# A change to a kernel

A Trainium2 kernel in Tile for eight cores. Each change is traced through the code before it is run; then its result is given, and at the end why.

## The kernel

This version passes the check below.

~~~python
from contextlib import ExitStack, contextmanager
import numpy as np
import ml_dtypes
from concourse import mybir
import concourse.bass as bass
F32 = mybir.dt.float32
BF = mybir.dt.bfloat16
AF = mybir.ActivationFunctionType
OP = mybir.AluOpType
AX = mybir.AxisListType
MAGIC = 12582912.0
ALL = ("core_a", "core_b", "hbm")
def input_shard_spec():
    return {
        "x": (ALL, None, None),
        "ctx_1024": (ALL, None, None),
        "L0_ffn_w_gate_up": (ALL, None),
        "L0_ffn_w_down": (ALL, None),
    }
def bc(ap, shape):
    return ap.to_broadcast(shape)
def kernel(tc, ins, outs):
    nc = tc.nc
    V, S, G, T = nc.vector, nc.scalar, nc.gpsimd, nc.tensor
    out = outs[0]
    idx = np.arange(128)
    p16 = idx % 16
    same = (idx[:, None] // 16) == (idx[None, :] // 16)
    trim = np.ones((128, 64), np.float32)
    trim[:, 0:16] = p16[:, None] <= np.arange(16)[None, :]
    cen = (p16[:, None] == np.arange(16)[None, :]) - 1.0 / 16
    selg = np.zeros((128, 128), np.float32)
    selg[idx // 16, idx] = 1.0
    onec = np.zeros((128, 31), np.float32)
    onec[:, 15] = 1.0
    table = np.concatenate([np.eye(128), same, trim, cen, selg, onec], axis=1).astype(ml_dtypes.bfloat16)
    ctab = nc.inline_tensor(table, name="ctab")
    etab = nc.inline_tensor(np.eye(128).astype(np.float32), name="etab")
    with tc.tile_pool(name="w", bufs=1) as W, tc.tile_pool(name="ps", bufs=1, space=bass.MemoryType.PSUM) as P:
        def sb(shape, dt=F32, name=None):
            return W.tile(shape, dt, name=name)
        _n = [0]
        def ps(dt=F32, n=512, parts=128, tag="g"):
            _n[0] += 1
            return P.tile([parts, n], dt, name=f"{tag}{_n[0]}", tag=tag, bufs={"g": 4, "x": 2}[tag])
        S.preload_act_table_set("natural_log_exp_and_others")
        kp = lambda nm: ins[nm][:, :].rearrange("(k p) n -> p k n", p=128)
        x_sb = sb([128, 256], BF, "x_sb")
        nc.sync.dma_start(out=x_sb[:], in_=ins["x"][:, :, :].rearrange("b t f -> (b t) f"))
        ct = sb([128, 495], BF, "ct")
        nc.scalar.dma_start(out=ct[:], in_=ctab[:, :])
        ident, bdmask, trimask, cenm = ct[:, 0:128], ct[:, 128:256], ct[:, 256:320], ct[:, 320:336]
        selg, onec = ct[0:8, 336:464], ct[:, 464:495]
        wk = sb([128, 2, 256], BF, "wk")
        nc.sync.dma_start(out=wk[:], in_=kp("L0_attn_Wk"))
        wbeta = sb([128, 2, 16], BF, "wbeta")
        nc.gpsimd.dma_start(out=wbeta[:], in_=kp("L0_attn_Wbeta"))
        wv = sb([128, 2, 256], BF, "wv")
        nc.scalar.dma_start(out=wv[:], in_=kp("L0_attn_Wv"))
        lnt = sb([128, 2, 2], BF, "lnt")
        hb = lambda nm: ins[nm][:, :].rearrange("(h g) e -> (g e) h", h=2)
        nc.gpsimd.dma_start(out=lnt[:, 0, :], in_=hb("L0_attn_ln_w"))
        nc.gpsimd.dma_start(out=lnt[:, 1, :], in_=hb("L0_attn_ln_b"))
        wq = sb([128, 2, 256], BF, "wq")
        nc.sync.dma_start(out=wq[:], in_=kp("L0_attn_Wq"))
        lnn = sb([8, 2, 16], BF, "lnn")
        nc.gpsimd.dma_start(out=lnn[:], in_=ins["L0_attn_ln_w"][:, :].rearrange("(h g) e -> g h e", h=2))
        wg1 = sb([128, 2, 16], BF, "wg1")
        nc.gpsimd.dma_start(out=wg1[:], in_=kp("L0_attn_Wg1"))
        wg2 = sb([16, 256], BF, "wg2")
        nc.gpsimd.dma_start(out=wg2[:], in_=ins["L0_attn_Wg2"][:, :])
        ctx_sb = sb([128, 128], BF, "ctx_sb")
        nc.sync.dma_start(out=ctx_sb[:], in_=ins["ctx_1024"][:, :, :].rearrange("b t f -> (b t) f"))
        xwk = sb([128, 2048], BF, "xwk")
        nc.sync.dma_start(out=xwk[:], in_=ins["L0_xattn_Wk"][:, :])
        gq = sb([128, 1], BF, "gq")
        nc.gpsimd.dma_start(out=gq[:], in_=ins["L0_xattn_gq"][:].rearrange("(p o) -> p o", o=1))
        gk = sb([128, 1], BF, "gk")
        nc.gpsimd.dma_start(out=gk[:], in_=ins["L0_xattn_gk"][:].rearrange("(p o) -> p o", o=1))
        nw = sb([128, 2], BF, "nw")
        nc.gpsimd.dma_start(out=nw[:], in_=ins["L0_attn_norm_w"][:].rearrange("(j r) -> r j", j=2))
        w1 = sb([88, 2, 256], BF, "w1")
        nc.sync.dma_start(out=w1[:], in_=ins["L0_ffn_w_gate_up"][:, :].rearrange("(i p) n -> p i n", p=88))
        w2 = sb([32, 704], BF, "w2")
        nc.sync.dma_start(out=w2[:], in_=ins["L0_ffn_w_down"][:, :])
        xwv = sb([128, 2048], BF, "xwv")
        nc.sync.dma_start(out=xwv[:], in_=ins["L0_xattn_Wv"][:, :])
        woa = sb([128, 2, 256], BF, "woa")
        nc.sync.dma_start(out=woa[:], in_=kp("L0_attn_Wo"))
        xwo = sb([128, 16, 256], BF, "xwo")
        nc.sync.dma_start(out=xwo[:], in_=ins["L0_xattn_Wo"][:, :].rearrange("(h p) n -> p h n", p=128))
        xwq = sb([128, 2, 2048], BF, "xwq")
        nc.sync.dma_start(out=xwq[:], in_=kp("L0_xattn_Wq"))
        eyef = sb([128, 128], F32, "eyef")
        nc.sync.dma_start(out=eyef[:], in_=etab[:, :])
        def const(val, nm, dt=F32):
            t = sb([128, 1], dt, nm)
            G.memset(t[:], val)
            return t
        eps6 = const(1e-6, "eps6")
        eps5 = const(1e-5, "eps5")
        ones = const(1.0, "ones", BF)
        nmag = const(-MAGIC, "nmag")
        nl128 = const(-float(np.log(128.0)), "nl128")
        ln2 = const(float(np.log(2.0)), "ln2")
        def rsqrt(outap, inap, scale, eps, tmp):
            S.activation(tmp, inap, AF.Ln, bias=eps, scale=scale)
            return S.activation(outap, tmp, AF.Exp, scale=-0.5)
        def sigmoid(outap, inap, clampt, bias=0.0):
            V.tensor_scalar(clampt, inap, -1.0, 40.0, OP.mult, OP.min)
            S.activation(clampt, clampt, AF.Exp)
            S.activation(clampt, clampt, AF.Ln, bias=1.0)
            return S.activation(outap, clampt, AF.Exp, scale=-1.0, bias=bias)
        H2 = lambda ap, fh: ap.rearrange("p (c f x) -> p c f x", c=4, f=2)[:, :, fh, :]
        xT = sb([128, 2, 128], BF, "xT")
        pt = ps(BF, 1024)
        for k in range(2):
            T.transpose(pt[:, 128 * k:128 * k + 128], x_sb[:, 128 * k:128 * k + 128], ident)
        for k in range(2):
            V.tensor_copy(xT[:, k, :].rearrange("p (c b t) -> p b c t", c=4, b=2),
                          pt[:, 128 * k:128 * k + 128].rearrange("p (b c t) -> p b c t", b=2, c=4))
        lnf = sb([128, 2, 2], F32, "lnf")
        G.tensor_copy(lnf[:], lnt[:])
        nlw = sb([128, 2], F32, "nlw")
        G.tensor_scalar(nlw[:], lnf[:, 0, :], -1.0, 0.0, OP.mult, OP.add)
        def proj(p, off, lhs):
            for fh in range(2):
                for k in range(2):
                    T.matmul(H2(p[:, off:off + 256], fh), lhs(k, fh), xT[:, k, :], start=k == 0, stop=k == 1)
        pK, pQB = ps(), ps()
        proj(pK, 0, lambda k, fh: wk[:, k, 128 * fh:128 * fh + 128])
        wbr = sb([128, 2, 256], BF, "wbr")
        G.tensor_copy(wbr[:].rearrange("p k (h e) -> p (k h) e", e=16), bc(wbeta[:].rearrange("p k h -> p (k h)").unsqueeze(2), [128, 32, 16]))
        proj(pK, 256, lambda k, fh: wv[:, k, 128 * fh:128 * fh + 128])
        proj(pQB, 256, lambda k, fh: wbr[:, k, 128 * fh:128 * fh + 128])
        proj(pQB, 0, lambda k, fh: wq[:, k, 128 * fh:128 * fh + 128])
        ksq = sb([128, 256], BF, "ksq")
        S.activation(ksq[:], pK[:, 0:256], AF.Square)
        pks = ps()
        T.matmul(pks[:, 0:256], bdmask, ksq[:], start=True, stop=True)
        ktl = sb([128, 256], F32, "ktl")
        rk = sb([128, 256], F32, "rk")
        rsqrt(rk[:], pks[:, 0:256], 1.0, eps6[:], ktl[:])
        t1 = sb([128, 256], F32, "t1")
        for fh in range(2):
            V.tensor_scalar(H2(t1[:], fh), H2(pK[:, 256:512], fh), lnf[:, 1, fh:fh + 1], nlw[:, fh:fh + 1], OP.subtract, OP.mult)
        kTn = sb([128, 256], BF, "kTn")
        V.tensor_tensor(out=kTn[:], in0=pK[:, 0:256], in1=rk[:], op=OP.mult)
        t0 = sb([128, 256], BF, "t0")
        for fh in range(2):
            V.scalar_tensor_tensor(out=H2(t0[:], fh), in0=H2(kTn[:], fh), scalar=lnf[:, 0, fh:fh + 1], in1=H2(t1[:], fh), op0=OP.mult, op1=OP.add)
        eta = sb([128, 256], F32, "eta")
        sigmoid(eta[:], pQB[:, 256:512], eta[:], bias=ln2[:])
        kTe = sb([128, 256], BF, "kTe")
        V.scalar_tensor_tensor(out=kTe[:], in0=kTn[:], scalar=-1.0, in1=eta[:], op0=OP.mult, op1=OP.mult)
        def expand(eng, dst, src):
            return eng.tensor_tensor(out=dst[:].rearrange("p f (g d) -> p f g d", g=8),
                                     in0=bc(src.rearrange("p (f d) -> p f d", f=4).unsqueeze(2), [128, 4, 8, 16]),
                                     in1=bc(bdmask.rearrange("p (g d) -> p g d", g=8).unsqueeze(1), [128, 4, 8, 16]), op=OP.mult)
        bd = lambda nm: [sb([128, 4, 128], BF, f"{nm}{c}") for c in range(4)]
        t0b, keb, knb, vb = bd("t0b"), bd("keb"), bd("knb"), bd("vb")
        C = lambda t, c: t[:, 64 * c:64 * c + 64]
        ch = [sb([128, 3, 64], F32, f"ch{c}") for c in range(4)]
        pw2n = ps()
        T.matmul(pw2n[:, 0:32], selg, lnn[:].rearrange("p h e -> p (h e)"), start=True, stop=True)
        lw2 = sb([128, 64], F32, "lw2")
        S.activation(lw2[:].rearrange("p (h b e) -> p h b e", h=2, b=2),
                     bc(pw2n[:, 0:32].rearrange("p (h e) -> p h e", h=2).unsqueeze(2), [128, 2, 2, 16]), AF.Square)
        for c in range(1, 4):
            G.tensor_copy(ch[c][:, 0, :], lw2[:])
        pC = ps()
        pQ = P.tile([128, 4, 64], F32, name="pQ", tag="q", bufs=1)
        akk = {}
        def make_c(c, eng):
            expand(eng, t0b[c], C(t0, c))
            for f in range(4):
                T.matmul(pC[:, 64 * c + 16 * f:64 * c + 16 * f + 16], t0b[c][:, f, :], cenm, start=True, stop=True)
        def make_a(c1, c):
            pa = ps()
            for f in range(4):
                T.matmul(pa[:, 128 * f:128 * f + 128], keb[c1][:, f, :], knb[c][:, f, :], start=True, stop=True)
            akk[c1, c] = sb([128, 4, 128], BF, f"akk{c1}{c}")
            return S.copy(akk[c1, c][:].rearrange("p f x -> p (f x)"), pa[:])
        v4 = [sb([128, 64], BF, f"v{c}") for c in range(4)]
        make_c(0, V)
        marks = [{} for _ in range(4)]
        V.tensor_scalar(v4[0][:], pC[:, 0:64], float(1e-6 ** -0.5), None, OP.mult)
        expand(V, knb[1], C(kTn, 1))
        expand(V, keb[0], C(kTe, 0))
        make_a(0, 1)
        make_c(1, V)
        marks[0]["v"] = V.tensor_copy(ch[1][:, 1, :], pC[:, 64:128])
        expand(V, keb[1], C(kTe, 1))
        expand(V, knb[2], C(kTn, 2))
        expand(G, t0b[2], C(t0, 2))
        expand(G, t0b[3], C(t0, 3))
        expand(V, knb[3], C(kTn, 3))
        expand(V, keb[2], C(kTe, 2))
        marks[0]["s"] = make_a(0, 2)
        for c in (2, 3):
            for f in range(4):
                marks[0]["t"] = T.matmul(pC[:, 64 * c + 16 * f:64 * c + 16 * f + 16], t0b[c][:, f, :], cenm, start=True, stop=True)
            V.tensor_copy(ch[c][:, 1, :], pC[:, 64 * c:64 * c + 64])
        def fe(ap):
            return ap.rearrange("p (f e) -> p f e", f=4)
        def b16(ap):
            return bc(ap.unsqueeze(2), [128, 4, 16])
        def chunk(c):
            mk = marks[c]
            kh = P.tile([128, 64], F32, name=f"kh{c}", tag="kh", bufs=1)
            for f in range(4):
                for c1 in range(c):
                    mk["t"] = T.matmul(kh[:, 16 * f:16 * f + 16], akk[c1, c][:, f, :], v4[c1][:, 16 * f:16 * f + 16], start=c1 == 0, stop=c1 == c - 1)
            pb = sb([128, 4, 64], F32, f"pb{c}")
            S.activation(pb[:, 0, :], kh[:], AF.Square)
            V.tensor_tensor(out=pb[:, 1:3, :], in0=bc(kh[:].unsqueeze(1), [128, 2, 64]), in1=ch[c][:, 0:2, :], op=OP.mult)
            s1 = sb([128, 4], F32, f"s1{c}")
            V.tensor_reduce(out=s1[:], in_=fe(pb[:, 0, :]), op=OP.add, axis=AX.X)
            lt = sb([128, 4], F32, f"lt{c}")
            rR = sb([128, 2, 4], F32, f"rR{c}")
            S.activation(lt[:], s1[:], AF.Ln, bias=eps6[:], scale=1.0 / 16)
            S.activation(rR[:, 1, :], lt[:], AF.Exp, scale=-1.0)
            mk["s"] = S.activation(rR[:, 0, :], lt[:], AF.Exp, scale=-0.5)
            V.tensor_tensor(out=pb[:, 3, :], in0=pb[:, 0, :], in1=ch[c][:, 0, :], op=OP.mult)
            s3 = sb([128, 3, 4], F32, f"s3{c}")
            V.tensor_reduce(out=s3[:].rearrange("p k f -> p (k f)"), in_=pb[:, 1:4, :].rearrange("p k (f e) -> p (k f) e", f=4),
                            op=OP.add, axis=AX.X)
            V.scalar_tensor_tensor(out=fe(ch[c][:, 2, :]), in0=b16(s3[:, 0, :]), scalar=-1.0 / 16, in1=fe(pb[:, 1, :]), op0=OP.mult, op1=OP.add)
            wt = sb([128, 2, 4], F32, f"wt{c}")
            wz = sb([128, 4], F32, f"wz{c}")
            pz = sb([128, 2, 64], F32, f"pz{c}")
            V.scalar_tensor_tensor(out=wt[:], in0=s3[:, 1:3, :], scalar=1.0 / 16, in1=rR[:], op0=OP.mult, op1=OP.mult)
            V.tensor_tensor(out=pz[:].rearrange("p k (f e) -> p k f e", f=4), in0=ch[c][:, 1:3, :].rearrange("p k (f e) -> p k f e", f=4),
                            in1=bc(rR[:].unsqueeze(3), [128, 2, 4, 16]), op=OP.mult)
            V.tensor_tensor(out=wz[:], in0=wt[:, 0, :], in1=wt[:, 1, :], op=OP.add)
            V.tensor_tensor(out=pz[:, 0, :], in0=pz[:, 0, :], in1=pz[:, 1, :], op=OP.add)
            V.tensor_tensor(out=wz[:], in0=wz[:], in1=rR[:, 1, :], op=OP.mult)
            V.tensor_tensor(out=fe(pz[:, 1, :]), in0=fe(kh[:]), in1=b16(wz[:]), op=OP.mult)
            mk["v"] = V.tensor_tensor(out=v4[c][:], in0=pz[:, 0, :], in1=pz[:, 1, :], op=OP.subtract)
        aq = [sb([128, 4, 4 - c, 16], BF, f"aq{c}") for c in range(4)]
        def make_q(c):
            n = 4 - c
            pa = ps()
            pav = pa[:, 0:64 * n].rearrange("p (f x) -> p f x", f=4)
            for f in range(4):
                T.matmul(pav[:, f, :], keb[c][:, f, :], qTn[:].rearrange("p (c f t) -> p c f t", c=4, f=4)[:, c:4, f, :], start=True, stop=True)
            V.tensor_tensor(out=aq[c][:].rearrange("p f c t -> p f (c t)"), in0=pav, in1=bc(trimask[:, 0:16 * n].unsqueeze(1), [128, 4, 16 * n]), op=OP.mult)
        def add_q(c, eng):
            expand(eng, vb[c], v4[c][:])
            for f in range(4):
                T.matmul(pQ[:, c:4, 16 * f:16 * f + 16], vb[c][:, f, :], aq[c][:, f, :, :],
                         start=(c == 0 and f == 0), stop=True, skip_group_check=True)
        chunk(1)
        make_a(1, 2)
        chunk(2)
        make_a(0, 3)
        make_a(1, 3)
        make_a(2, 3)
        chunk(3)
        @contextmanager
        def after(c, eng="vst"):
            with ExitStack() as st:
                for e in eng:
                    st.enter_context(tc.issue_after(marks[c][e].ins))
                yield
        with after(0, "vs"):
            sigq = sb([128, 256], F32, "sigq")
            sigmoid(sigq[:], pQB[:, 0:256], sigq[:])
            qTn = sb([128, 256], BF, "qTn")
            V.tensor_tensor(out=qTn[:], in0=sigq[:], in1=pQB[:, 0:256], op=OP.mult)
            pg1 = ps()
            for k in range(2):
                T.matmul(pg1[0:16, 0:128], wg1[:, k, :], xT[:, k, :], start=k == 0, stop=k == 1)
            g1T = sb([16, 128], BF, "g1T")
            V.tensor_copy(g1T[:], pg1[0:16, 0:128])
            pg = ps()
            for fh in range(2):
                T.matmul(H2(pg[:, 0:256], fh), wg2[:, 128 * fh:128 * fh + 128], g1T[:], start=True, stop=True)
            sig = sb([128, 256], F32, "sig")
            sigmoid(sig[:], pg[:, 0:256], sig[:])
            wsig = sb([128, 256], F32, "wsig")
            qbs = sb([128, 256], F32, "qbs")
            for fh in range(2):
                G.tensor_scalar(H2(wsig[:], fh), H2(sig[:], fh), lnf[:, 0, fh:fh + 1], 0.0, OP.mult, OP.add)
                V.scalar_tensor_tensor(out=H2(qbs[:], fh), in0=H2(qTn[:], fh), scalar=lnf[:, 1, fh:fh + 1], in1=H2(sig[:], fh), op0=OP.add, op1=OP.mult)
        for c in range(3):
            make_q(c)
            add_q(c, V)
        expand(G, keb[3], C(kTe, 3))
        make_q(3)
        add_q(3, V)
        def qdq(wt, parts, tiles, n, nm):
            am = sb([parts, tiles], F32, nm + "am")
            V.tensor_reduce(out=am[:], in_=wt, op=OP.max, axis=AX.X, apply_absolute_value=True)
            sc = sb([parts, tiles], F32, nm + "sc")
            V.tensor_scalar(sc[:], am[:], 1.0 / 127.0, 1e-8, OP.mult, OP.max)
            iv = sb([parts, tiles], F32, nm + "iv")
            V.reciprocal(iv[:], sc[:])
            qq = sb([parts, tiles, n], F32, nm + "qq")
            o = sb([parts, tiles, n], BF, nm + "o")
            for i in range(tiles):
                G.tensor_scalar(qq[:, i, :], wt[:, i, :], iv[:, i:i + 1], MAGIC, OP.mult, OP.add)
                V.tensor_scalar(o[:, i, :], qq[:, i, :], MAGIC, sc[:, i:i + 1], OP.subtract, OP.mult)
            return o
        with after(1):
            w1q = qdq(w1[:], 88, 2, 256, "w1")
            w2q = qdq(w2[:].unsqueeze(1), 32, 1, 704, "w2")
            pay = sb([128, 550], BF, "pay")
            G.memset(pay[64:128, 512:544], 0.0)
            pw = ps(BF, 1024, tag="x")
            for k in range(2):
                for i in range(2):
                    T.transpose(pw[:, 176 * k + 88 * i:176 * k + 88 * i + 88], w1q[:, i, 128 * k:128 * k + 128], ident[0:88, 0:88])
            V.tensor_copy(pay[:, 0:352], pw[:, 0:352])
            pw2 = ps(BF, 1024, tag="x")
            for i in range(6):
                n = 128 if i < 5 else 64
                T.transpose(pw2[0:n, 32 * i:32 * i + 32], w2q[:, 0, 128 * i:128 * i + n], ident[0:32, 0:32])
            V.tensor_copy(pay[:, 352:512], pw2[:, 0:160])
            V.tensor_copy(pay[0:64, 512:544], pw2[0:64, 160:192])
            with nc.allow_low_precision(reason="column means of the quantised weights"):
                V.tensor_reduce(out=pay[:, 544:550], in_=pay[:, 352:544].rearrange("p (i o) -> p i o", i=6), op=OP.add, axis=AX.X)
        wall = sb([128, 8, 550], BF, "wall")
        with tc.collective(replica_groups=[list(range(8))], shared_outs=[wall[:]], sems=1) as cc:
            (recv,) = cc.sems
            cc.remote_dma_broadcast_einops(wall[:], pay[:], remote_sem=recv, repeat="R p f -> S p R f")
            cc.wait_inc(recv, 16, acquire=[wall[:]])
        wms = sb([128, 6], F32, "wms")
        V.tensor_reduce(out=wms[:], in_=wall[:, :, 544:550].rearrange("p r i -> p i r"), op=OP.add, axis=AX.X)
        wmb = sb([128, 6], BF, "wmb")
        V.tensor_scalar(wmb[:], wms[:], 1.0 / 256, None, OP.mult)
        with after(0):
            cT = sb([128, 128], BF, "cT")
            pc = ps(BF, 1024, tag="x")
            T.transpose(pc[:, 0:128], ctx_sb[:], ident)
            V.tensor_copy(cT[:], pc[:, 0:128])
            gqk = sb([128, 1], F32, "gqk")
            G.tensor_tensor(out=gqk[:], in0=gq[:], in1=gk[:], op=OP.mult)
            kTr = sb([128, 16, 128], BF, "kTr")
            xsq = sb([128, 16, 128], BF, "xsq")
            kTx = sb([128, 16, 128], BF, "kTx")
            vT = sb([128, 16, 128], BF, "vT")
            vwo = sb([128, 2, 8, 257], BF, "vwo")
            hs = lambda t, g: t[:, 4 * g:4 * g + 4, :].rearrange("p h x -> p (h x)")
            for g in range(4):
                pk = ps(tag="x")
                for i in range(4):
                    h = 4 * g + i
                    T.matmul(pk[:, 128 * i:128 * i + 128], xwk[:, 128 * h:128 * h + 128], cT[:], start=True, stop=True)
                S.copy(hs(kTr, g), pk[:])
                G.tensor_tensor(out=hs(xsq, g), in0=hs(kTr, g), in1=hs(kTr, g), op=OP.mult)
        with after(1):
            for g in range(4):
                pv = ps(tag="x")
                for i in range(4):
                    h = 4 * g + i
                    T.matmul(pv[:, 128 * i:128 * i + 128], xwv[:, 128 * h:128 * h + 128], cT[:], start=True, stop=True)
                S.copy(hs(vT, g), pv[:])
            pks2 = ps(tag="x")
            for h in range(16):
                T.matmul(pks2[0:16, 0:128], onec[:, 15 - h:31 - h], xsq[:, h, :], start=h == 0, stop=h == 15)
            xtl = sb([16, 128], F32, "xtl")
            xrr = sb([16, 128], F32, "xrr")
            rsqrt(xrr[:], pks2[0:16, 0:128], 1.0 / 128, eps5[0:16, :], xtl[:])
            xrh = sb([16, 2, 128], BF, "xrh")
            V.tensor_copy(xrh[:, 0, :], xrr[:])
            V.tensor_tensor(out=xrh[:, 1, :], in0=xrr[:], in1=xrh[:, 0, :], op=OP.subtract)
        id16 = sb([16, 16, 128], BF, "id16")
        G.tensor_copy(id16[:], bc(ident[0:16, 0:16].unsqueeze(2), [16, 16, 128]))
        V.tensor_scalar(gqk[:], gqk[:], float(1.0 / np.sqrt(128.0)), None, OP.mult)
        for g in range(4):
            with after(1 + g // 2):
                pk = ps(tag="x")
                for i in range(4):
                    for e in range(2):
                        T.matmul(pk[:, 128 * i:128 * i + 128], id16[:, 4 * g + i, :], xrh[:, e, :], start=e == 0, stop=e == 1)
                V.scalar_tensor_tensor(out=hs(kTx, g), in0=hs(kTr, g), scalar=gqk[:], in1=pk[:], op0=OP.mult, op1=OP.mult)
        wom = sb([128, 16], F32, "wom")
        womb = sb([128, 16], BF, "womb")
        wf = sb([128, 16, 128], F32, "wf")
        G.tensor_tensor(out=wf[:], in0=xwo[:, :, 0:128], in1=xwo[:, :, 128:256], op=OP.add)
        for n in (64, 32, 16, 8, 4, 2):
            G.tensor_tensor(out=wf[:, :, 0:n], in0=wf[:, :, 0:n], in1=wf[:, :, n:2 * n], op=OP.add)
        G.tensor_tensor(out=wom[:], in0=wf[:, :, 0], in1=wf[:, :, 1], op=OP.add)
        G.tensor_scalar(womb[:], wom[:], 1.0 / 256, 0.0, OP.mult, OP.add)
        with after(2):
            for hp in range(8):
                pv = ps(tag="x")
                for b in range(2):
                    for i in range(2):
                        T.matmul(pv[64 * i:64 * i + 64, 256 * b:256 * b + 256], vT[:, 2 * hp + i, 64 * b:64 * b + 64], xwo[:, 2 * hp + i, :], start=True, stop=True)
                (S.copy if hp % 2 == 0 else V.tensor_copy)(vwo[:, :, hp, 0:256], pv[:].rearrange("p (b n) -> p b n", b=2))
            pm = ps(tag="x")
            for hp in range(8):
                for b in range(2):
                    for i in range(2):
                        T.matmul(pm[64 * i:64 * i + 64, 8 * b + hp:8 * b + hp + 1], vT[:, 2 * hp + i, 64 * b:64 * b + 64], womb[:, 2 * hp + i:2 * hp + i + 1], start=True, stop=True)
            V.tensor_copy(vwo[:, :, :, 256], pm[:, 0:16].rearrange("p (b h) -> p b h", b=2))
        with after(1, 'vs'):
            nwf = sb([128, 2], F32, "nwf")
            V.tensor_copy(nwf[:], nw[:])
            wop = sb([128, 2, 257], BF, "wop")
            wsum = sb([128, 2], F32, "wsum")
            for j in range(2):
                S.activation(wop[:, j, 0:256], woa[:, j, :], AF.Copy, scale=nwf[:, j:j + 1], accum_out=wsum[:, j:j + 1])
            V.tensor_scalar(wop[:, :, 256], wsum[:], 1.0 / 256, None, OP.mult)
            xc = sb([128, 256], F32, "xc")
            xst = sb([128, 6], F32, "xst")
            V.bn_stats(out=xst[:], in_=x_sb[:])
            xmv = sb([128, 2], F32, "xmv")
            V.bn_aggr(out=xmv[:], in_=xst[:])
            V.tensor_scalar(xc[:], x_sb[:], xmv[:, 0:1], None, OP.subtract)
        og = sb([128, 256], F32, "og")
        sqb = sb([128, 2, 256], BF, "sqb")
        tr = sb([128, 4, 256], F32, "tr")
        ogT = sb([128, 2, 2, 4, 16], BF, "ogT")
        for lo, hi in ((0, 3), (3, 4)):
            n = hi - lo
            cs = slice(64 * lo, 64 * hi)
            pQf = pQ[:, lo:hi, :].rearrange("p c x -> p (c x)")
            S.activation(sqb[:, 0, cs], pQf, AF.Square)
            pr = ps()
            T.matmul(pr[:, 0:64 * n], bdmask, sqb[:, 0, cs], start=True, stop=True)
            V.tensor_tensor(out=og[:, cs], in0=pQf, in1=wsig[:, cs], op=OP.mult)
            rsqrt(tr[:, 1, cs], pr[:, 0:64 * n], 1.0 / 16, eps6[:], tr[:, 0, cs])
            V.tensor_tensor(out=og[:, cs], in0=og[:, cs], in1=tr[:, 1, cs], op=OP.mult)
            V.tensor_tensor(out=og[:, cs], in0=og[:, cs], in1=qbs[:, cs], op=OP.add)
            S.activation(sqb[:, 1, cs], og[:, cs], AF.Square)
            pr = ps()
            T.matmul(pr[:, 0:64 * n], bdmask, sqb[:, 1, cs], start=True, stop=True)
            rsqrt(tr[:, 3, cs], pr[:, 0:64 * n], 1.0 / 16, eps6[:], tr[:, 2, cs])
            ov = lambda t: t.rearrange("p (c f t) -> p c f t", c=n, f=4)
            V.tensor_tensor(out=ogT[:, :, :, lo:hi, :].rearrange("p f b c t -> p c (f b) t"), in0=ov(og[:, cs]), in1=ov(tr[:, 3, cs]), op=OP.mult)
        py = ps()
        for j in range(2):
            T.matmul(py[:, 0:257], ogT[:, j, :, :, :].rearrange("p b c t -> p (b c t)"), wop[:, j, :], start=j == 0, stop=j == 1)
        def sumsq_ln(y, nm):
            junk = sb([128, 256], BF, nm + "j")
            s = sb([128, 1], F32, nm + "s")
            S.activation(junk[:], y, AF.Square, accum_out=s[:])
            l = sb([128, 1], F32, nm + "l")
            S.activation(l[:], s[:], AF.Ln, bias=eps5[:], scale=1.0 / 256)
            rr = sb([128, 1], F32, nm + "r")
            S.activation(rr[:], l[:], AF.Exp, scale=-0.5)
            return l, rr
        y1b = sb([128, 256], BF, "y1b")
        y1 = sb([128, 256], F32, "y1")
        mu1 = sb([128, 1], F32, "mu1")
        V.tensor_copy(mu1[:], py[:, 256:257])
        V.scalar_tensor_tensor(out=y1b[:], in0=py[:, 0:256], scalar=mu1[:], in1=xc[:], op0=OP.subtract, op1=OP.add)
        V.scalar_tensor_tensor(out=y1[:], in0=py[:, 0:256], scalar=mu1[:], in1=xc[:], op0=OP.subtract, op1=OP.add)
        l1, r1 = sumsq_ln(y1[:], "n1")
        R1d = sb([128, 1], F32, "R1d")
        hl1 = sb([128, 1], F32, "hl1")
        S.activation(R1d[:], l1[:], AF.Exp, scale=-1.0, bias=nl128[:])
        S.activation(hl1[:], l1[:], AF.Copy, scale=-0.5)
        x1 = sb([128, 256], F32, "x1")
        G.tensor_scalar(x1[:], y1[:], r1[:], 0.0, OP.mult, OP.add)
        x1T = sb([128, 2, 128], BF, "x1T")
        p1 = ps(BF, 1024)
        for k in range(2):
            T.transpose(p1[:, 128 * k:128 * k + 128], y1b[:, 128 * k:128 * k + 128], ident)
        V.tensor_copy(x1T[:].rearrange("p k x -> p (k x)"), p1[:, 0:256])
        qTx = sb([128, 16, 128], BF, "qTx")
        sqT = sb([128, 16, 128], BF, "sqT")
        pss = P.tile([128, 16], F32, name="pss", tag="kh", bufs=1)
        for g in range(4):
            pq = ps()
            for i in range(4):
                h = 4 * g + i
                for k in range(2):
                    T.matmul(pq[:, 128 * i:128 * i + 128], xwq[:, k, 128 * h:128 * h + 128], x1T[:, k, :], start=k == 0, stop=k == 1)
            qg = qTx[:, 4 * g:4 * g + 4, :].rearrange("p h x -> p (h x)")
            V.tensor_copy(qg, pq[:])
            S.activation(sqT[:, 4 * g:4 * g + 4, :].rearrange("p h x -> p (h x)"), qg, AF.Square)
            for i in range(4):
                h = 4 * g + i
                T.matmul(pss[:, h:h + 1], sqT[:, h, :], ones[:], start=True, stop=True)
        tq = sb([128, 16], F32, "tq")
        rq = sb([128, 16], F32, "rq")
        S.activation(tq[:], pss[:], AF.Ln, bias=eps5[:], scale=R1d[:])
        S.activation(rq[:], tq[:], AF.Exp, scale=-0.5, bias=hl1[:])
        prob = sb([128, 16, 64], BF, "prob")
        pT = sb([128, 8, 128], BF, "pT")
        pO = P.tile([128, 512], F32, name="pO", tag="q", bufs=1)
        sm = sb([128, 16, 64], F32, "sm")
        ex = sb([128, 16, 64], F32, "ex")
        mx = sb([128, 16], F32, "mx")
        den = sb([128, 16], F32, "den")
        rden = sb([128, 16], F32, "rden")
        for g in range(4):
            psx = ps()
            hg = slice(4 * g, 4 * g + 4)
            for i in range(4):
                h = 4 * g + i
                for b in range(2):
                    T.matmul(psx[64 * b:64 * b + 64, 64 * i:64 * i + 64], qTx[:, h, 64 * b:64 * b + 64], kTx[:, h, 64 * b:64 * b + 64], start=True, stop=True)
            sv = psx[:, 0:256].rearrange("p (h x) -> p h x", h=4)
            V.tensor_reduce(out=mx[:, hg], in_=sv, op=OP.max, axis=AX.X)
            V.tensor_tensor(out=sm[:, hg, :], in0=sv, in1=bc(mx[:, hg].unsqueeze(2), [128, 4, 64]), op=OP.subtract)
        for g in range(4):
            hg = slice(4 * g, 4 * g + 4)
            (G if g in (1, 3) else V).tensor_tensor(out=sm[:, hg, :], in0=sm[:, hg, :], in1=bc(rq[:, hg].unsqueeze(2), [128, 4, 64]), op=OP.mult)
            S.activation(ex[:, hg, :], sm[:, hg, :], AF.Exp)
            V.tensor_reduce(out=den[:, hg], in_=ex[:, hg, :], op=OP.add, axis=AX.X)
            V.reciprocal(rden[:, hg], den[:, hg])
            (G if g in (0,) else V).tensor_tensor(out=prob[:, hg, :], in0=ex[:, hg, :], in1=bc(rden[:, hg].unsqueeze(2), [128, 4, 64]), op=OP.mult)
            pp = ps(BF, 1024)
            for i in range(2):
                T.transpose(pp[:, 128 * i:128 * i + 128], prob[:, 4 * g + 2 * i:4 * g + 2 * i + 2, :].rearrange("p h x -> p (h x)"), ident)
            S.copy(pT[:, 2 * g:2 * g + 2, :].rearrange("p h x -> p (h x)"), pp[:, 0:256])
            for i in range(2):
                hp = 2 * g + i
                for b in range(2):
                    T.matmul(pO[64 * b:64 * b + 64, 0:257], pT[:, hp, 64 * b:64 * b + 64], vwo[:, b, hp, :],
                             start=hp == 0, stop=hp == 7, skip_group_check=True)
        y2 = sb([128, 256], F32, "y2")
        mu2 = sb([128, 1], F32, "mu2")
        V.tensor_copy(mu2[:], pO[:, 256:257])
        V.scalar_tensor_tensor(out=y2[:], in0=pO[:, 0:256], scalar=mu2[:], in1=x1[:], op0=OP.subtract, op1=OP.add)
        l2, r2 = sumsq_ln(y2[:], "n2")
        ax = sb([128, 1], F32, "ax")
        V.tensor_reduce(out=ax[:], in_=y2[:], op=OP.max, axis=AX.X, apply_absolute_value=True)
        axc = sb([128, 1], F32, "axc")
        V.tensor_scalar(axc[:], ax[:], 1.0 / 127.0, 1e-30, OP.mult, OP.max)
        ia = sb([128, 1], F32, "ia")
        V.reciprocal(ia[:], axc[:])
        ix = sb([128, 1], F32, "ix")
        V.scalar_tensor_tensor(out=ix[:], in0=r2[:], scalar=1e8, in1=ia[:], op0=OP.mult, op1=OP.min)
        xr = sb([128, 256], F32, "xr")
        V.tensor_scalar(xr[:], y2[:], ix[:], MAGIC, OP.mult, OP.add)
        sx = sb([128, 1], F32, "sx")
        V.tensor_tensor(out=sx[:], in0=axc[:], in1=r2[:], op=OP.mult)
        V.tensor_scalar(sx[:], sx[:], 1e-8, None, OP.max)
        x2 = sb([128, 256], F32, "x2")
        G.tensor_scalar(x2[:], y2[:], r2[:], 0.0, OP.mult, OP.add)
        px = ps()
        for k in range(2):
            T.transpose(px[:, 128 * k:128 * k + 128], xr[:, 128 * k:128 * k + 128], eyef[:])
        xqT = sb([128, 2, 128], BF, "xqT")
        V.tensor_scalar(xqT[:].rearrange("p k x -> p (k x)"), px[:, 0:256], MAGIC, None, OP.subtract)
        gp, up = [], []
        for t in range(2):
            for lst, base in ((gp, 0), (up, 4)):
                p = ps()
                for k in range(2):
                    T.matmul(p[:, 0:352], xqT[:, k, :], wall[:, base + 2 * t:base + 2 * t + 2, 176 * k:176 * k + 176], start=k == 0, stop=k == 1)
                lst.append(p)
        hh = sb([128, 704], F32, "hh")
        ee = sb([128, 704], F32, "ee")
        ah2 = sb([128, 2], F32, "ah2")
        for t in range(2):
            sl = slice(352 * t, 352 * t + 352)
            sil = S.activation(ee[:, sl], gp[t][:, 0:352], AF.Silu, scale=sx[:])
            V.tensor_tensor(out=hh[:, sl], in0=ee[:, sl], in1=up[t][:, 0:352], op=OP.mult)
            V.tensor_reduce(out=ah2[:, t:t + 1], in_=hh[:, sl], op=OP.max, axis=AX.X, apply_absolute_value=True)
        with tc.issue_after(sil.ins):
            S.preload_act_table_set("natural_log_exp_and_others")
        ah = sb([128, 1], F32, "ah")
        V.tensor_tensor(out=ah[:], in0=ah2[:, 0:1], in1=ah2[:, 1:2], op=OP.max)
        sh = sb([128, 1], F32, "sh")
        V.tensor_scalar(sh[:], ah[:], sx[:], 1.0 / 127.0, OP.mult, OP.mult)
        V.tensor_scalar(sh[:], sh[:], 1e-8, None, OP.max)
        ih = sb([128, 1], F32, "ih")
        V.reciprocal(ih[:], sh[:])
        V.tensor_tensor(out=ih[:], in0=ih[:], in1=sx[:], op=OP.mult)
        hT = sb([128, 6, 128], BF, "hT")
        pd = ps()
        for t in range(2):
            n3 = 384 if t == 0 else 320
            V.tensor_scalar(hh[:, 384 * t:384 * t + n3], hh[:, 384 * t:384 * t + n3], ih[:], MAGIC, OP.mult, OP.add)
            ph = ps()
            for i in range(3):
                ii = 3 * t + i
                n = 128 if ii < 5 else 64
                T.transpose(ph[0:n, 128 * i:128 * i + 128], hh[:, 128 * ii:128 * ii + n], eyef[:])
            if t == 0:
                S.activation(hT[:, 0:3, :].rearrange("p k x -> p (k x)"), ph[:, 0:384], AF.Identity, bias=nmag[:])
            else:
                V.tensor_scalar(hT[:, 3:5, :].rearrange("p k x -> p (k x)"), ph[:, 0:256], MAGIC, None, OP.subtract)
                V.tensor_scalar(hT[0:64, 5, :], ph[0:64, 256:384], MAGIC, None, OP.subtract)
        for i in range(6):
            n = 128 if i < 5 else 64
            T.matmul(pd[:, 0:256], hT[0:n, i, :], wall[0:n, :, 352 + 32 * i:384 + 32 * i], start=i == 0, stop=i == 5, skip_group_check=True)
        for i in range(6):
            n = 128 if i < 5 else 64
            T.matmul(pd[:, 256:257], hT[0:n, i, :], wmb[0:n, i:i + 1], start=False, stop=i == 5, skip_group_check=True)
        y3 = sb([128, 256], F32, "y3")
        V.scalar_tensor_tensor(out=y3[:], in0=pd[:, 0:256], scalar=sh[:], in1=x2[:], op0=OP.mult, op1=OP.add)
        m3 = sb([128, 1], F32, "m3")
        nm3 = sb([128, 1], F32, "nm3")
        V.tensor_tensor(out=m3[:], in0=pd[:, 256:257], in1=sh[:], op=OP.mult)
        V.tensor_scalar(nm3[:], m3[:], -1.0, None, OP.mult)
        jk = sb([128, 256], BF, "jk")
        s3s = sb([128, 1], F32, "s3s")
        S.activation(jk[:], y3[:], AF.Square, bias=nm3[:], accum_out=s3s[:])
        l3 = sb([128, 1], F32, "l3")
        r3 = sb([128, 1], F32, "r3")
        rsqrt(r3[:], s3s[:], 1.0 / 256, eps5[:], l3[:])
        yo = sb([128, 256], BF, "yo")
        V.tensor_scalar(yo[:], y3[:], m3[:], r3[:], OP.subtract, OP.mult)
        every = sb([128, 8, 256], BF, "every")
        with tc.collective(replica_groups=[list(range(8))], shared_outs=[every[:]], sems=1) as cc:
            (recv,) = cc.sems
            cc.remote_dma_broadcast_einops(every[:], yo[:], remote_sem=recv, repeat="R p f -> S p R f")
            cc.wait_inc(recv, 16, acquire=[every[:]])
        nc.sync.dma_start(out=out[:, :, :].rearrange("(r b) t f -> (b t) r f", r=8), in_=every[:])
~~~

## The check

Each version is built for the chip and then run in the instruction-level simulator with its race detector on. The run must end, and the outputs must be finite and agree with the reference within bounds. A version can fail by a data race, a semaphore race, a deadlock, NaN or inf, wrong values, a read of memory that it has not written, or a refusal by the build. The simulator fills memory that was never written with NaN and refuses most reads of bytes that still belong to an earlier tile. Tile gives a tile its slot at its first write; tiles of one tag take their slots in the order in which the code first writes them, while other ready work may be reordered; a deadlock over slots is found when the kernel is built.

## Change 1, to the kernel above

~~~diff
--- before.py
+++ after.py
@@ -54,13 +54,13 @@
         wk = sb([128, 2, 256], BF, "wk")
         nc.sync.dma_start(out=wk[:], in_=kp("L0_attn_Wk"))
         wbeta = sb([128, 2, 16], BF, "wbeta")
-        nc.gpsimd.dma_start(out=wbeta[:], in_=kp("L0_attn_Wbeta"))
+        nc.scalar.dma_start(out=wbeta[:], in_=kp("L0_attn_Wbeta"))
         wv = sb([128, 2, 256], BF, "wv")
-        nc.scalar.dma_start(out=wv[:], in_=kp("L0_attn_Wv"))
+        nc.sync.dma_start(out=wv[:], in_=kp("L0_attn_Wv"))
         lnt = sb([128, 2, 2], BF, "lnt")
         hb = lambda nm: ins[nm][:, :].rearrange("(h g) e -> (g e) h", h=2)
-        nc.gpsimd.dma_start(out=lnt[:, 0, :], in_=hb("L0_attn_ln_w"))
-        nc.gpsimd.dma_start(out=lnt[:, 1, :], in_=hb("L0_attn_ln_b"))
+        nc.scalar.dma_start(out=lnt[:, 0, :], in_=hb("L0_attn_ln_w"))
+        nc.scalar.dma_start(out=lnt[:, 1, :], in_=hb("L0_attn_ln_b"))
         wq = sb([128, 2, 256], BF, "wq")
         nc.sync.dma_start(out=wq[:], in_=kp("L0_attn_Wq"))
         lnn = sb([8, 2, 16], BF, "lnn")
@@ -126,26 +126,26 @@
         def proj(p, off, lhs):
             for fh in range(2):
                 for k in range(2):
-                    T.matmul(H2(p[:, off:off + 256], fh), lhs(k, fh), xT[:, k, :], start=k == 0, stop=k == 1)
+                    m = T.matmul(H2(p[:, off:off + 256], fh), lhs(k, fh), xT[:, k, :], start=k == 0, stop=k == 1)
+            return m
         pK, pQB = ps(), ps()
         proj(pK, 0, lambda k, fh: wk[:, k, 128 * fh:128 * fh + 128])
-        wbr = sb([128, 2, 256], BF, "wbr")
-        G.tensor_copy(wbr[:].rearrange("p k (h e) -> p (k h) e", e=16), bc(wbeta[:].rearrange("p k h -> p (k h)").unsqueeze(2), [128, 32, 16]))
         proj(pK, 256, lambda k, fh: wv[:, k, 128 * fh:128 * fh + 128])
-        proj(pQB, 256, lambda k, fh: wbr[:, k, 128 * fh:128 * fh + 128])
-        proj(pQB, 0, lambda k, fh: wq[:, k, 128 * fh:128 * fh + 128])
         ksq = sb([128, 256], BF, "ksq")
         S.activation(ksq[:], pK[:, 0:256], AF.Square)
         pks = ps()
         T.matmul(pks[:, 0:256], bdmask, ksq[:], start=True, stop=True)
+        proj(pQB, 256, lambda k, fh: bc(wbeta[:, k, 8 * fh:8 * fh + 8].unsqueeze(2), [128, 8, 16]))
+        marks = [{} for _ in range(5)]
+        marks[4]["t"] = proj(pQB, 0, lambda k, fh: wq[:, k, 128 * fh:128 * fh + 128])
         ktl = sb([128, 256], F32, "ktl")
         rk = sb([128, 256], F32, "rk")
-        rsqrt(rk[:], pks[:, 0:256], 1.0, eps6[:], ktl[:])
+        marks[4]["s"] = rsqrt(rk[:], pks[:, 0:256], 1.0, eps6[:], ktl[:])
         t1 = sb([128, 256], F32, "t1")
         for fh in range(2):
             V.tensor_scalar(H2(t1[:], fh), H2(pK[:, 256:512], fh), lnf[:, 1, fh:fh + 1], nlw[:, fh:fh + 1], OP.subtract, OP.mult)
         kTn = sb([128, 256], BF, "kTn")
-        V.tensor_tensor(out=kTn[:], in0=pK[:, 0:256], in1=rk[:], op=OP.mult)
+        marks[4]["v"] = V.tensor_tensor(out=kTn[:], in0=pK[:, 0:256], in1=rk[:], op=OP.mult)
         t0 = sb([128, 256], BF, "t0")
         for fh in range(2):
             V.scalar_tensor_tensor(out=H2(t0[:], fh), in0=H2(kTn[:], fh), scalar=lnf[:, 0, fh:fh + 1], in1=H2(t1[:], fh), op0=OP.mult, op1=OP.add)
@@ -183,7 +183,6 @@
             return S.copy(akk[c1, c][:].rearrange("p f x -> p (f x)"), pa[:])
         v4 = [sb([128, 64], BF, f"v{c}") for c in range(4)]
         make_c(0, V)
-        marks = [{} for _ in range(4)]
         V.tensor_scalar(v4[0][:], pC[:, 0:64], float(1e-6 ** -0.5), None, OP.mult)
         expand(V, knb[1], C(kTn, 1))
         expand(V, keb[0], C(kTe, 0))
@@ -192,8 +191,8 @@
         marks[0]["v"] = V.tensor_copy(ch[1][:, 1, :], pC[:, 64:128])
         expand(V, keb[1], C(kTe, 1))
         expand(V, knb[2], C(kTn, 2))
-        expand(G, t0b[2], C(t0, 2))
-        expand(G, t0b[3], C(t0, 3))
+        expand(V, t0b[2], C(t0, 2))
+        expand(V, t0b[3], C(t0, 3))
         expand(V, knb[3], C(kTn, 3))
         expand(V, keb[2], C(kTe, 2))
         marks[0]["s"] = make_a(0, 2)
@@ -289,6 +288,71 @@
         expand(G, keb[3], C(kTe, 3))
         make_q(3)
         add_q(3, V)
+        with after(4):
+            cT = sb([128, 128], BF, "cT")
+            pc = ps(BF, 1024, tag="x")
+            T.transpose(pc[:, 0:128], ctx_sb[:], ident)
+            V.tensor_copy(cT[:], pc[:, 0:128])
+            gqk = sb([128, 1], F32, "gqk")
+            kTr = sb([128, 16, 128], BF, "kTr")
+            xsq = sb([128, 16, 128], BF, "xsq")
+            kTx = sb([128, 16, 128], BF, "kTx")
+            vT = sb([128, 16, 128], BF, "vT")
+            vwo = sb([128, 2, 8, 257], BF, "vwo")
+            hs = lambda t, g: t[:, 4 * g:4 * g + 4, :].rearrange("p h x -> p (h x)")
+            for g in range(4):
+                pk = ps(tag="x")
+                for i in range(4):
+                    h = 4 * g + i
+                    T.matmul(pk[:, 128 * i:128 * i + 128], xwk[:, 128 * h:128 * h + 128], cT[:], start=True, stop=True)
+                S.copy(hs(kTr, g), pk[:])
+                G.tensor_tensor(out=hs(xsq, g), in0=hs(kTr, g), in1=hs(kTr, g), op=OP.mult)
+        with after(1):
+            for g in range(4):
+                pv = ps(tag="x")
+                for i in range(4):
+                    h = 4 * g + i
+                    T.matmul(pv[:, 128 * i:128 * i + 128], xwv[:, 128 * h:128 * h + 128], cT[:], start=True, stop=True)
+                S.copy(hs(vT, g), pv[:])
+            pks2 = ps(tag="x")
+            for h in range(16):
+                T.matmul(pks2[0:16, 0:128], onec[:, 15 - h:31 - h], xsq[:, h, :], start=h == 0, stop=h == 15)
+            xtl = sb([16, 128], F32, "xtl")
+            xrr = sb([16, 128], F32, "xrr")
+            rsqrt(xrr[:], pks2[0:16, 0:128], 1.0 / 128, eps5[0:16, :], xtl[:])
+            xrh = sb([16, 2, 128], BF, "xrh")
+            V.tensor_copy(xrh[:, 0, :], xrr[:])
+            V.tensor_tensor(out=xrh[:, 1, :], in0=xrr[:], in1=xrh[:, 0, :], op=OP.subtract)
+        G.tensor_tensor(out=gqk[:], in0=gq[:], in1=gk[:], op=OP.mult)
+        G.tensor_scalar(gqk[:], gqk[:], float(1.0 / np.sqrt(128.0)), 0.0, OP.mult, OP.add)
+        for g in range(4):
+            with after(1 + g // 2):
+                pk = ps(tag="x")
+                for i in range(4):
+                    for e in range(2):
+                        T.matmul(pk[:, 128 * i:128 * i + 128], bc(ident[0:16, 4 * g + i:4 * g + i + 1], [16, 128]), xrh[:, e, :], start=e == 0, stop=e == 1)
+                V.scalar_tensor_tensor(out=hs(kTx, g), in0=hs(kTr, g), scalar=gqk[:], in1=pk[:], op0=OP.mult, op1=OP.mult)
+        wom = sb([128, 16], F32, "wom")
+        womb = sb([128, 16], BF, "womb")
+        wf = sb([128, 16, 128], F32, "wf")
+        G.tensor_tensor(out=wf[:], in0=xwo[:, :, 0:128], in1=xwo[:, :, 128:256], op=OP.add)
+        for n in (64, 32, 16, 8, 4, 2):
+            G.tensor_tensor(out=wf[:, :, 0:n], in0=wf[:, :, 0:n], in1=wf[:, :, n:2 * n], op=OP.add)
+        G.tensor_tensor(out=wom[:], in0=wf[:, :, 0], in1=wf[:, :, 1], op=OP.add)
+        G.tensor_scalar(womb[:], wom[:], 1.0 / 256, 0.0, OP.mult, OP.add)
+        with after(2):
+            for hp in range(8):
+                pv = ps(tag="x")
+                for b in range(2):
+                    for i in range(2):
+                        T.matmul(pv[64 * i:64 * i + 64, 256 * b:256 * b + 256], vT[:, 2 * hp + i, 64 * b:64 * b + 64], xwo[:, 2 * hp + i, :], start=True, stop=True)
+                (S.copy if hp % 2 == 0 else V.tensor_copy)(vwo[:, :, hp, 0:256], pv[:].rearrange("p (b n) -> p b n", b=2))
+            pm = ps(tag="x")
+            for hp in range(8):
+                for b in range(2):
+                    for i in range(2):
+                        T.matmul(pm[64 * i:64 * i + 64, 8 * b + hp:8 * b + hp + 1], vT[:, 2 * hp + i, 64 * b:64 * b + 64], womb[:, 2 * hp + i:2 * hp + i + 1], start=True, stop=True)
+            V.tensor_copy(vwo[:, :, :, 256], pm[:, 0:16].rearrange("p (b h) -> p b h", b=2))
         def qdq(wt, parts, tiles, n, nm):
             am = sb([parts, tiles], F32, nm + "am")
             V.tensor_reduce(out=am[:], in_=wt, op=OP.max, axis=AX.X, apply_absolute_value=True)
@@ -329,73 +393,6 @@
         V.tensor_reduce(out=wms[:], in_=wall[:, :, 544:550].rearrange("p r i -> p i r"), op=OP.add, axis=AX.X)
         wmb = sb([128, 6], BF, "wmb")
         V.tensor_scalar(wmb[:], wms[:], 1.0 / 256, None, OP.mult)
-        with after(0):
-            cT = sb([128, 128], BF, "cT")
-            pc = ps(BF, 1024, tag="x")
-            T.transpose(pc[:, 0:128], ctx_sb[:], ident)
-            V.tensor_copy(cT[:], pc[:, 0:128])
-            gqk = sb([128, 1], F32, "gqk")
-            G.tensor_tensor(out=gqk[:], in0=gq[:], in1=gk[:], op=OP.mult)
-            kTr = sb([128, 16, 128], BF, "kTr")
-            xsq = sb([128, 16, 128], BF, "xsq")
-            kTx = sb([128, 16, 128], BF, "kTx")
-            vT = sb([128, 16, 128], BF, "vT")
-            vwo = sb([128, 2, 8, 257], BF, "vwo")
-            hs = lambda t, g: t[:, 4 * g:4 * g + 4, :].rearrange("p h x -> p (h x)")
-            for g in range(4):
-                pk = ps(tag="x")
-                for i in range(4):
-                    h = 4 * g + i
-                    T.matmul(pk[:, 128 * i:128 * i + 128], xwk[:, 128 * h:128 * h + 128], cT[:], start=True, stop=True)
-                S.copy(hs(kTr, g), pk[:])
-                G.tensor_tensor(out=hs(xsq, g), in0=hs(kTr, g), in1=hs(kTr, g), op=OP.mult)
-        with after(1):
-            for g in range(4):
-                pv = ps(tag="x")
-                for i in range(4):
-                    h = 4 * g + i
-                    T.matmul(pv[:, 128 * i:128 * i + 128], xwv[:, 128 * h:128 * h + 128], cT[:], start=True, stop=True)
-                S.copy(hs(vT, g), pv[:])
-            pks2 = ps(tag="x")
-            for h in range(16):
-                T.matmul(pks2[0:16, 0:128], onec[:, 15 - h:31 - h], xsq[:, h, :], start=h == 0, stop=h == 15)
-            xtl = sb([16, 128], F32, "xtl")
-            xrr = sb([16, 128], F32, "xrr")
-            rsqrt(xrr[:], pks2[0:16, 0:128], 1.0 / 128, eps5[0:16, :], xtl[:])
-            xrh = sb([16, 2, 128], BF, "xrh")
-            V.tensor_copy(xrh[:, 0, :], xrr[:])
-            V.tensor_tensor(out=xrh[:, 1, :], in0=xrr[:], in1=xrh[:, 0, :], op=OP.subtract)
-        id16 = sb([16, 16, 128], BF, "id16")
-        G.tensor_copy(id16[:], bc(ident[0:16, 0:16].unsqueeze(2), [16, 16, 128]))
-        V.tensor_scalar(gqk[:], gqk[:], float(1.0 / np.sqrt(128.0)), None, OP.mult)
-        for g in range(4):
-            with after(1 + g // 2):
-                pk = ps(tag="x")
-                for i in range(4):
-                    for e in range(2):
-                        T.matmul(pk[:, 128 * i:128 * i + 128], id16[:, 4 * g + i, :], xrh[:, e, :], start=e == 0, stop=e == 1)
-                V.scalar_tensor_tensor(out=hs(kTx, g), in0=hs(kTr, g), scalar=gqk[:], in1=pk[:], op0=OP.mult, op1=OP.mult)
-        wom = sb([128, 16], F32, "wom")
-        womb = sb([128, 16], BF, "womb")
-        wf = sb([128, 16, 128], F32, "wf")
-        G.tensor_tensor(out=wf[:], in0=xwo[:, :, 0:128], in1=xwo[:, :, 128:256], op=OP.add)
-        for n in (64, 32, 16, 8, 4, 2):
-            G.tensor_tensor(out=wf[:, :, 0:n], in0=wf[:, :, 0:n], in1=wf[:, :, n:2 * n], op=OP.add)
-        G.tensor_tensor(out=wom[:], in0=wf[:, :, 0], in1=wf[:, :, 1], op=OP.add)
-        G.tensor_scalar(womb[:], wom[:], 1.0 / 256, 0.0, OP.mult, OP.add)
-        with after(2):
-            for hp in range(8):
-                pv = ps(tag="x")
-                for b in range(2):
-                    for i in range(2):
-                        T.matmul(pv[64 * i:64 * i + 64, 256 * b:256 * b + 256], vT[:, 2 * hp + i, 64 * b:64 * b + 64], xwo[:, 2 * hp + i, :], start=True, stop=True)
-                (S.copy if hp % 2 == 0 else V.tensor_copy)(vwo[:, :, hp, 0:256], pv[:].rearrange("p (b n) -> p b n", b=2))
-            pm = ps(tag="x")
-            for hp in range(8):
-                for b in range(2):
-                    for i in range(2):
-                        T.matmul(pm[64 * i:64 * i + 64, 8 * b + hp:8 * b + hp + 1], vT[:, 2 * hp + i, 64 * b:64 * b + 64], womb[:, 2 * hp + i:2 * hp + i + 1], start=True, stop=True)
-            V.tensor_copy(vwo[:, :, :, 256], pm[:, 0:16].rearrange("p (b h) -> p b h", b=2))
         with after(1, 'vs'):
             nwf = sb([128, 2], F32, "nwf")
             V.tensor_copy(nwf[:], nw[:])
~~~

### Trace

1. The hunks, in the diff's order.
 - Loads: `wbeta` and both halves of `lnt` move from the gpsimd queue to scalar; `wv` moves from scalar to sync.
 - `proj` returns its last matmul. `wbr` and its G copy go; the beta projection takes a [128, 8, 16] broadcast of `wbeta` as stationary operand. The `pks` matmul now precedes both `pQB` projections, which touches tag "g". `marks` grows to five, moves up, and `marks[4]` gets "t", "s" and "v".
 - The later `marks = [{} for _ in range(4)]` goes.
 - `t0b[2]` and `t0b[3]` are expanded on V.
 - The cross-attention key/value block moves ahead of `qdq`, with its first part under `after(4)`. `gqk` is scaled on G. `id16` goes, replaced by a broadcast column of `ident`. Tag "x" changes order.
 - The old copy of that block is deleted.

2. Loads. Does any of the moved transfers cast? The Trainium skill's DMA page ties casting to the GpSimd queue, so an fp32 source for a BF tile would be illegal on scalar. `ln_w` is staged as BF `lnt` and then widened by `G.tensor_copy(lnf[:], lnt[:])`; that staging would be pointless for an fp32 source. `wk`, `wq` and `wv` come from the same inputs and already load into BF over sync and scalar, so `wbeta` is in all likelihood BF as well. The dtype of the inputs is not printed, so a small doubt stays.
 Shapes: `hb` gives (g e) with strides 16 and 1, merging to 128 steps of 1, and h with stride 128. That is 256 elements, one short descriptor each, far under 65,535 per engine. Each half writes its own `lnt[:, j, :]`. Readers are `lnf` on G for `lnt`, and now TensorE for `wbeta`; Tile generates these waits from the tile accesses.

3. The `wbeta` operand. Old: `wbr[p, k, 16h+e] = wbeta[p, k, h]`, sliced at 128*fh, so h runs from 8*fh to 8*fh+7. New: `wbeta[:, k, 8 * fh:8 * fh + 8].unsqueeze(2)` to [128, 8, 16]. For fh=0, column 0 is h=0, column 17 is h=1, column 127 is h=7; for fh=1, column 0 is h=8 and column 127 is h=15. Values agree.
 Is it a legal stationary operand? It lies in SBUF, is BF, takes 128 partitions from dim 0 and has 128 columns with steps [1, 8], [0, 16]. The skill's SBUF page gives an operand as a start address plus step/count pairs over up to four dims, so a step of 0 fits the encoding. A moving operand of more than two dims already appears in `wall[:, base + 2 * t:base + 2 * t + 2, ...]`, whose shape [128, 2, 176] is written to a flat 352-column output, so there the builder matches counts. For a stationary operand of three dims no printed line shows a builder rule either way. A refusal is a remaining doubt rather than a finding.

4. PSUM groups in `pQB`. Order: fh=0 k=0 start, k=1 stop, fh=1 likewise, first at offset 256 and then at offset 0. Each start clears the bank's bits, but each group has closed before the next opens, so no partial sum is overwritten. The groups write disjoint columns and finished data remain. `pK` keeps the order 0, then 256. `pks` has a bank of its own and one group with start and stop.

5. Tag "g", four slots. First writes: `pt`, `pK`, `pks`, `pQB`, then `pw2n`. Fifth: `pw2n` takes the slot of `pt`, whose last readers are the two `xT` copies. Sixth: `pC` is first written in `make_c(0, V)`; free by then are `pw2n` (after `lw2`), `pks` (after the Ln of `rsqrt`) and `pK` (after `t1` and `kTn`). Does `pQB` before `pC` block something? It is held until `qTn`, as its readers `eta`, `sigq` and `qTn` require, and `pC` until the `ch[3]` copy; two slots remain for `make_a`, each freed by its own `S.copy`. Does `sigq` wait on a later g tile? It waits for `marks[0]` "v" and "s", and "s" is the copy of `make_a(0, 2)`, which needs only one of those slots. No cycle.

6. `marks`. `marks[4]["t"]` is the matmul returned by `proj`, whose `m` is bound in every loop; "s" is the Exp returned by `rsqrt`; "v" is the `kTn` multiply. `after(4)` reads `.ins` of each, as `after` does elsewhere. `marks[0..3]` are filled by the same lines as before, and the list is created before all of them. `chunk(1)` to `chunk(3)` precede `after(1)` and `after(2)`. All edges point backward in the code.

7. `t0b` on V. `expand` reads `t0` and `bdmask` in SBUF and writes `t0b[2]` and `t0b[3]`, all starting at partition 0, so both inputs share a quadrant. The matmuls into `pC` for c=2 and 3 follow as readers.

8. Moved block, names. `cT`, `kTr`, `xsq`, `vT`, `vwo`, `hs` and `gqk` are defined before use. `gqk` is written by G after its tile call, scaled by G in place, and read by V in the `kTx` step. Both Pool instructions cover partitions 0..127 identically, so each core reads its own partitions. The product with 0.0 added is the old value. `ctx_sb`, `xwk`, `xwv` and `xwo` are loaded at the top.

9. `ident` column. Old: `id16[p, h, m] = ident[p, h]`. New: `bc(ident[0:16, 4 * g + i:4 * g + i + 1], [16, 128])`. For g=0 i=0, column 0; g=2 i=1, column 9; g=3 i=3, column 15. Contraction over 16 partitions picks row h of `xrh` and spreads it over 128 outputs; the hi and lo halves accumulate with start at e=0. The operand is two-dimensional with column step 0, inside the range that the TensorE page gives for fast weight load. Values agree; that operand is at least a plain one.

10. Tag "x", two slots. New order: `pc`, four `pk`, four `pv`, `pks2`, four `pk`, eight `pv`, `pm`, `pw`, `pw2`. First trips: `pc` is freed by the `cT` copy, `pk` g=0 by `S.copy`, and so on alternately. Middle: `pks2` is freed by the Ln inside `rsqrt`, and the next `pk` needs `xrh`, made from that result. Last: `pm` is freed by the `vwo` column copy, which needs `womb`; `womb` comes from `xwo` over G only. `pw` then waits on an `x` slot freed by an eighth `pv`'s evacuation or `pm`'s. Could `pm` need anything behind `pw`? `pay`, `wall` and `wms` feed only the feed-forward part, and `wmb` is not `womb`. No cycle. Chunks use tags "g" and "kh", so waiting for `marks[2]` depends on no x tile.

11. The collective. `pay` is still wholly written before the broadcast (columns 0:352, 352:512, both halves of 512:544, 544:550). `wall` has no earlier writer; `cc.wait_inc(recv, 16, acquire=[wall[:]])` precedes `wms`. Nothing in semaphores changed. SBUF shrinks by `wbr` and `id16`.

12. Weighing. No fault is established. The riskiest new access is the three-dim, step-0 stationary `wbeta` operand; step 3 shows it has 128 columns with the right values and an encodable pattern, though builder acceptance is not printed. Second is a possible cast on the scalar queue, made unlikely by the BF staging into `lnf`. The forecast is a pass.

Verdict before the run: it passes the check (chance of passing: 83 in 100).

### Result

The version was refused by the build.

~~~text
AssertionError: matmul: the stationary operand (lhsT) lowers to [[32, 128], [1, 8], [0, 16]], which must be a [K, M] pattern with exactly one free dimension (got 3 dims including the partition dim); slice or rearrange lhsT so its free dims merge (the compiler back end: "RHS AP can only have one free dimension")
~~~

## Trying a fix

The message says that a stationary operand may have one free dimension besides the partitions. Its `[32, 128]` is the partition dim: a `wbeta` row holds 2 × 16 = 32 elements. `[1, 8]` steps over the eight heads of `wbeta[:, k, 8 * fh:8 * fh + 8]`, and `[0, 16]` is the added broadcast. Steps 1 and 0 cannot merge into one dimension, so the beta `proj` line set off the refusal; step 3 left this only as a doubt. A repair has to supply 128 evenly stepped columns. Separate matmuls per head would start outputs at multiples of 16 partitions, off the 32-partition tile positions. Materialising `wbr` beside its projection leaves the new matmul order alone. The `ident` column with step 0 has one free dimension, `[0, 128]`, and stays.

~~~diff
--- before.py
+++ after.py
@@ -136,5 +136,7 @@
         pks = ps()
         T.matmul(pks[:, 0:256], bdmask, ksq[:], start=True, stop=True)
-        proj(pQB, 256, lambda k, fh: bc(wbeta[:, k, 8 * fh:8 * fh + 8].unsqueeze(2), [128, 8, 16]))
+        wbr = sb([128, 2, 256], BF, "wbr")
+        G.tensor_copy(wbr[:].rearrange("p k (h e) -> p (k h) e", e=16), bc(wbeta[:].rearrange("p k h -> p (k h)").unsqueeze(2), [128, 32, 16]))
+        proj(pQB, 256, lambda k, fh: wbr[:, k, 128 * fh:128 * fh + 128])
         marks = [{} for _ in range(5)]
         marks[4]["t"] = proj(pQB, 0, lambda k, fh: wq[:, k, 128 * fh:128 * fh + 128])
~~~

Each slice of `wbr` lowers to 128 partitions and one free run of 128 elements, with the same values as the original kernel. It costs 1 KiB per partition, already present before the change, and no PSUM slot. The copy waits only for `wbeta`, so it closes no cycle. What remains is a second fault hidden by the early refusal: the step-0 `ident` column, or the new order of tag "x". Both look sound on recount. Chance of passing: 87 in 100.

The patched version passed the check.

The run confirms that `wbr[:, k, 128 * fh:128 * fh + 128]` is accepted and that the rest of change 1 passes with it; the patched version was not run on a chip. The patch cures the fault for the check, adding no order beyond the data dependence. It gives up the removal of `wbr` and its G copy. "off the 32-partition tile positions" holds only for the odd multiples of 16.

## Why change 1 failed

The rule that decides the case comes from the message alone: after merging, the stationary operand of a plain matmul (no DoubleRow `perf_mode`), as here, must have exactly one free dimension. Before the change, `wbr` protected the beta projection: the G copy wrote the expansion out, so each slice was a single run of 128 elements at step 1. The `ident` column passes in the patched version, so a step of 0 as such is not what was refused.

On a chip. The build refuses this version, so no program exists and nothing reaches a chip.

The trace in hindsight. Step 3 went wrong. It recounted the columns correctly and named the steps "[1, 8], [0, 16]", but took legality from the SBUF page's general four-dim operand encoding and from a moving operand, `wall[:, base + 2 * t:base + 2 * t + 2, ...]`. Neither settles what the build accepts as `lhsT`. It called refusal "a remaining doubt", and step 12 ranked it first yet forecast a pass.

The printed code gave a hint: the passing kernel spends a G copy and a [128, 2, 256] tile to flatten this very broadcast, and its multi-dim stationary `ogT` slice is first rearranged to `"p b c t -> p (b c t)"`. These are hints and not a rule.

Step 9 reached the right finding for the `ident` column. Step 5 listed `pks` before `pQB` as first writes, correctly, and no run contradicts its slot trace: the patched version keeps that order and passes.

To carry over. When a change feeds a broadcast straight into a matmul as `lhsT`, write out its lowered steps and counts and check that the free dims merge into one; a multi-dim moving operand elsewhere is no evidence for the stationary side.
